# A change to a kernel

A Trainium2 kernel in raw Bass. Each change is traced through the code before it is run; then its result is given, and at the end why.

## The inputs

The reference program's inputs, by name, type and shape:

~~~text
L0_attn_x: float32 [4, 1024, 1024]
L0_attn_Wq: float32 [1024, 1024]
L0_attn_Wk: float32 [256, 1024]
L0_attn_Wv: float32 [256, 1024]
L0_attn_Wo: float32 [1024, 1024]
L0_ffn_in_gamma: float32 [1024]
L0_ffn_in_beta: float32 [1024]
L0_ffn_agg_w: float32 [1024, 1024]
L0_ffn_agg_b: float32 [1024]
L0_ffn_pn_gamma: float32 [1024]
L0_ffn_pn_beta: float32 [1024]
L0_ffn_d1_w: float32 [1024, 4096]
L0_ffn_d1_b: float32 [4096]
L0_ffn_d2_w: float32 [4096, 1024]
L0_ffn_d2_b: float32 [1024]
L0_ffn_bc_w: float32 [1024, 1024]
L0_ffn_bc_b: float32 [1024]
L0_ffn_gate_w: float32 [1024, 1024]
L0_ffn_gate_b: float32 [1024]
L0_ffn_out_gamma: float32 [1024]
L0_ffn_out_beta: float32 [1024]
~~~

## The kernel

This version passes the check below. Parts that the changes do not touch are left out, as marked.

~~~python
from contextlib import ExitStack
import concourse.bass as bass
from concourse import mybir
F32 = mybir.dt.float32
F32R = mybir.dt.float32r
ACT = mybir.ActivationFunctionType
ALU = mybir.AluOpType
AX = mybir.AxisListType
P = 128
B, T, C = 4, 1024, 1024
HEADS, KV, HS = 16, 4, 64
WINDOW, SINK = 512, 4
HID = 4096
KB = C // P
TB = T // P
HB = HID // P
BANK = 512
WB = WINDOW // P
WIDE = (WB + 1) * P
NEG = -3.0e38
SCALE = HS ** -0.5
# ... lines 22 to 29 left out
COLS = 32
# ... lines 31 to 39 left out
class LayerNormStats:
    def __init__(self, stats_done, var_done, rstd_done, eps_added, wait_over):
        self.wait_over = wait_over
        self.stats_done, self.var_done = stats_done, var_done
        self.rstd_done, self.eps_added = rstd_done, eps_added
def ln_statistics(dve, ln, n, src, rows, st, mv):
    for half in range(2):
        last = dve.bn_stats(st[0:rows, half, :], src[:, half * BANK:(half + 1) * BANK])
    last.then_inc(ln.stats_done, 1)
    dve.wait_ge(ln.stats_done, n + 1)
    dve.sem_inc(ln.wait_over, 1)
    dve.bn_aggr(mv[0:rows, :], st[0:rows, :, :]).then_inc(ln.var_done, 1)
def ln_rstd(pool, ln, n, mv, rstd, rows, eps, minus_half):
    pool.wait_ge(ln.var_done, n + 1)
    pool.tensor_tensor(rstd[0:rows, 1:2], mv[0:rows, 1:2], eps[0:rows, :], ALU.add).then_inc(ln.eps_added, 1)
    pool.wait_ge(ln.eps_added, n + 1)
    pool.tensor_tensor(rstd[0:rows, 0:1], rstd[0:rows, 1:2], minus_half[0:rows, :],
                       ALU.pow).then_inc(ln.rstd_done, 1)
def ln_apply(dve, ln, n, dst, src, mv, rstd, rows):
    dve.wait_ge(ln.rstd_done, n + 1)
    return dve.tensor_scalar(dst, src, mv[0:rows, 0:1], rstd[0:rows, 0:1], ALU.subtract, ALU.mult)
# ... lines 61 to 91 left out
def attend(nc, shared, y_stored, WT, Y, BC, XS, x, gate_w, Wq, Wk, Wv, in_gamma, in_beta, agg_w, agg_b, pn_gamma, pn_beta, d1_w, d1_b, d2_w, d2_b,
           bc_w, bc_b):
    with ExitStack() as ctx:
        def sb(name, shape, dt=F32):
            return ctx.enter_context(nc.sbuf_tensor(name, shape, dt))
        def ps(name, cols):
            return ctx.enter_context(nc.psum_tensor(name, [P, cols], F32))
        def sem(name):
            return ctx.enter_context(nc.semaphore(name))
        WIDTH = WIDE + SINK
        SINKS = GROUP * SINK
        x_hi, x_lo, w, ident = shared
        k_hi = sb("k_hi", [P, K_TILES, TB, P + SINK], F32R)
        k_lo = sb("k_lo", [P, K_TILES, TB, P + SINK], F32R)
        v = sb("v", [P, 3, TB, 2, HS])
        q = sb("q", [P, GROUP, T], F32R)
        q_hi, q_lo = q[:, 0:GROUP // 2, :], q[:, GROUP // 2:GROUP, :]
        probs = sb("probs", [P, 2 * GROUP, WIDTH])
        xn = [sb(f"xn{t}", [P, C])[:, :] for t in range(2)]
        pt = sb("pt", [P, PT_SLOTS, GROUP, P])
        mask = sb("mask", [P, WIDTH])
        mask4 = sb("mask4", [P, WIDE])
        y = [sb(f"y{n}", [P, 2 * P]) for n in range(2)]
        neg_max, row_sum, inv_sum = (sb(n, [P, 2 * GROUP]) for n in ("neg_max", "row_sum", "inv_sum"))
        fold = sb("fold", [P, 2, B])
        st = [sb(f"st{s}", [P, 2, 6]) for s in range(2)]
        mv = [sb(f"mv{s}", [P, 2]) for s in range(2)]
        rstd = [sb(f"rstd{s}", [P, 2]) for s in range(2)]
        eps_x, eps_ffn, minus_half = sb("eps_x", [P, 1]), sb("eps_ffn", [P, 1]), sb("minus_half", [P, 1])
        fw = [sb(f"fw{s}", [P, 4 * BANK]) for s in range(2)]
        rows = sb("rows", [P, BANK])
        small_rows = sb("small_rows", [P, C + KV * HS])
        thought = small_rows[0:B, 0:C]
        t_rows = small_rows[COLS:COLS + B, 0:C]
        bias_rows = small_rows[64:64 + B, 0:C]
        pt_sink = [small_rows[96:96 + SINKS, BANK * n:BANK * n + BANK].rearrange("p (h q) -> p h q", h=GROUP)
                   for n in range(2)]
        v_sink = small_rows[96:96 + SINKS, C:C + KV * HS].rearrange("p (g d) -> p g d", d=HS)
        own_head = sb("own_head", [SINKS, GROUP])
        sink_cols = [sb(f"sink_cols{n}", [P, GROUP, SINK]) for n in range(2)]
        affine = sb("affine", [P, 4, KB])
        d1_bias_rows = sb("d1_bias_rows", [P, HB, B])
        h_pre = sb("h_pre", [P, HB, B])
        cols = sb("cols", [P, HB * B + COLS - B])
        cols_view = cols[:, 0:HB * B].rearrange("p (k b) -> p k b", b=B)
        probs_flat, pt_flat = probs[:, :, :].rearrange("p s n -> p (s n)"), pt[:, :, :, :].rearrange("p s h q -> p (s h q)")
        first_raw = [probs_flat[:, C * i:C * i + C] for i in range(5)]
        first_x = xn + [pt_flat[:, C * i:C * i + C] for i in range(3)]
        vec_rows = y[0][0:4 * KB + HB, 0:P]
# ... lines 141 to 143 left out
        f_ps = o_ps
        f_cols = f_ps[:, 0:KB * B]
        small_loaded, bias_loaded, last_loaded = sem("small_loaded"), sem("bias_loaded"), sem("last_loaded")
        x_loaded = [sem(f"x_loaded{s}") for s in range(2)]
        first_x_loaded = [sem(f"first_x{s}") for s in range(5)]
        first_raw_loaded = [sem(f"first_raw{s}") for s in range(5)]
        raw_loaded = [sem(f"raw_loaded{s}") for s in range(2)]
        w_loaded = [sem(f"w_loaded{s}") for s in range(2)]
        kw_loaded = sem("kw_loaded")
        w_stored = [sem(f"w_stored{s}") for s in range(3)]
        vec_turned, vec_ready = sem("vec_turned"), sem("vec_ready")
        fw_loaded = [sem(f"fw_loaded{s}") for s in range(2)]
        raw_gate_loaded = [sem(f"raw_gate{n}") for n in range(2)]
        gate_high, gate_split, ahead_loaded = sem("gate_high"), sem("gate_split"), sem("ahead_loaded")
        bc_stored, xs_stored = sem("bc_stored"), sem("xs_stored")
# ... lines 159 to 164 stand in the diff
        x_full, x_high, x_taken = sem("x_full"), sem("x_high"), sem("x_taken")
        scores_ready, masked, exp_done = sem("scores_ready"), sem("masked"), sem("exp_done")
        inv_ready, normed = sem("inv_ready"), sem("normed")
        turned, pt_ready, pv_done, y_ready = sem("turned"), sem("pt_ready"), sem("pv_done"), sem("y_ready")
        fw_used, rows_ready, f_turned = sem("fw_used"), sem("rows_ready"), sem("f_turned")
        summed = sem("summed")
        t_rows_ready, cols_ready = sem("t_rows_ready"), sem("cols_ready")
        hid_turned, hid_ready, gelu_done = sem("hid_turned"), sem("hid_ready"), sem("gelu_done")
        folded, biased, thought_ready = sem("folded"), sem("biased"), sem("thought_ready")
        last_normed, rows_zeroed = sem("last_normed"), sem("rows_zeroed")
        AGG_TILES = 4
        D1_TILES, D2_TILES = 16, 16
        STEP_TILES = D1_TILES + D2_TILES
        BC0 = AGG_TILES + B * STEP_TILES
        FW_ALL = BC0 + AGG_TILES
        d1_view = d1_w.rearrange("(k p) (c n) -> c k p n", p=P, c=2)
        pairs_of = [m.rearrange("(k two p) n -> k p two n", two=2, p=P) for m in (agg_w, d2_w, bc_w)]
        def fw_source(n):
            if n < AGG_TILES:
# ... lines 184 to 186 left out
            t = (n - AGG_TILES) % STEP_TILES
            if t < D1_TILES:
                return d1_view[t // KB, t % KB]
# ... lines 190 to 199 left out
        HIDDEN_AT = [{2 + KB: 0, 2 + D1_TILES: 1}] * (B - 1) + [{2 + KB: 0, D1_TILES - 1: 1}]
# ... lines 201 to 204 left out
        STEPS = 3 * KB
# ... lines 206 to 233 left out
        FIRST = (V0, V0 + 1, K0, 0, 1)
# ... lines 235 to 237 left out
        ORDER = [("w", t, half) for t in FIRST[0:2] for half in range(2)]
        for t in range(TB + 1):
# ... lines 240 to 243 left out
            if t == 1:
                ORDER += [("w", FIRST[2], half) for half in range(2)]
            if t == 5:
                ORDER.append(("k", 0, 0))
        ORDER += [("w", t, half) for t in FIRST[3:] for half in range(2)]
# ... lines 249 to 262 left out
        def weight_rows(t):
            if t < K0:
                return [Wq[bass.ts(head_of(t // 2, t % 2, half), HS), :] for half in range(2)]
            W, row = (Wk, t - K0) if t < V0 else (Wv, t - V0)
            return [W[bass.ts(2 * row + half, HS), :] for half in range(2)]
        def stores_before(t):
            return t // 2 + 1 if t < K0 else t - K0
        def turned_in(b, s):
            if b == 0 and s in LATER:
                return "w", LATER[s]
            if b + 1 < B and 0 <= s - TURN0 < TB:
                return "x", b + 1, s - TURN0
            return None
        def turned_no(item):
            return LATER_NO[item[1]] if item[0] == "w" else len(LATER) + TB * (item[1] - 1) + item[2]
        def x_in(b, t):
            return xn[t % 2] if b else first_x[t % 5]
        def x_bank(u, half):
            return t_ps[(turns_before(u - 1) + min(turns_of((u - 1) % TB), 2) + half) % 2][:, :]
        def x_half(b, n):
            return 2 * len(LATER) + 2 * TB * (b - 1) + n
# ... lines 284 to 292 stand in the diff
                def fw_load(n):
                    if n >= FW_ALL:
                        return
                    if n >= 2:
                        sp.wait_ge(fw_used, n - 1)
                    two = n < AGG_TILES or n >= BC0 or (n - AGG_TILES) % STEP_TILES >= D1_TILES
                    dst = fw[n % 2][:, :].rearrange("p (two n) -> p two n", two=2) if two else fw[n % 2][:, :]
                    sp.dma_start(dst, fw_source(n)).then_inc(fw_loaded[n % 2], 16)
                def v_weights(slot):
                    sp.wait_ge(w_stored[slot], 16 * (KV + 1))
                    sp.dma_start(w[:, slot, :].bitcast(F32), WT[V0 + slot, :, :]).then_inc(w_loaded[slot], 16)
                def q_weights(g, slot):
                    sp.dma_start(w[:, slot, :].bitcast(F32), WT[2 * g + slot, :, :]).then_inc(w_loaded[slot], 16)
                def k_weights(m):
                    sp.wait_ge(w_stored[2], 32)
                    sp.dma_start(w[:, 2, :].bitcast(F32), WT[K0 + m, :, :]).then_inc(kw_loaded, 16)
                def store_weights(t):
                    slot = weight_slot(t)
                    if t in FIRST:
# ... lines 312 to 347 left out
                for t in range(2):
                    sp.dma_start(x_in(0, t), x[0, bass.ts(t, P), :]).then_inc(first_x_loaded[t], 16)
                sp.wait_ge(rows_zeroed, 1)
                sp.dma_start(thought, x[:, T - 1, :]).then_inc(last_loaded, 16)
                sp.dma_start(bias_rows, agg_b.partition_broadcast(B)).then_inc(bias_loaded, 16)
                for n, vec in enumerate((in_gamma, in_beta, pn_gamma, pn_beta)):
                    sp.dma_start(vec_rows[KB * n:KB * n + KB, :], vec.rearrange("(k p) -> k p", p=P)).then_inc(small_loaded, 16)
                sp.dma_start(vec_rows[4 * KB:4 * KB + HB, :], d1_b.rearrange("(k p) -> k p", p=P)).then_inc(small_loaded, 16)
                wait_made("x", 0, 1)
                sp.dma_start(x_in(0, 5), x[0, bass.ts(5, P), :]).then_inc(first_x_loaded[0], 16)
# ... lines 358 to 360 left out
                sp.dma_start(x_in(0, 6), x[0, bass.ts(6, P), :]).then_inc(first_x_loaded[1], 16)
                for i in (3, 4):
                    for half, rows_of in enumerate(weight_rows(FIRST[i])):
                        sp.dma_start(first_raw[i][bass.ts(half, HS), :], rows_of).then_inc(first_raw_loaded[i], 16)
                for t in FIRST[0:3]:
                    store_weights(t)
                for n in range(2, AGG_TILES + 2):
# ... lines 368 to 380 left out
                for t in FIRST[3:]:
                    store_weights(t)
                n = AGG_TILES + 2
                for b in range(B):
                    for s in range(UNITS):
# ... lines 386 to 402 left out
                        if b == B - 1:
# ... lines 404 to 411 left out
                            for k in GATE_AT.get(s, ()):
                                if k + 2 < KB:
# ... lines 414 to 433 left out
                for half in range(2):
                    sp.dma_start(BC[:, half, :], t_rows).then_inc(bc_stored, 16)
# ... lines 436 to 438 left out
            def _(pool):
                pool.memset(ident[:, :], 0.0)
                pool.memset(eps_x[:, :], EPS_X)
                pool.memset(eps_ffn[:, :], EPS_FFN)
                pool.memset(minus_half[:, :], -0.5)
# ... lines 444 to 464 left out
                                       base=SINK - 1, pattern=[[SINK, GROUP]], channel_multiplier=-1
                                       ).then_inc(own_ready, 1)
                def load_x(b, t):
                    if b == 0:
                        if t >= 5:
                            pool.wait_ge(j_full, NUMBER["x", 0, 2 * (t - 5) + 1] + 1)
                        pool.dma_start(x_in(0, t), x[0, bass.ts(t, P), :]).then_inc(first_x_loaded[t % 5], 16)
                        return
                    if t >= 2:
                        pool.wait_ge(x_full, x_half(b, 2 * (t - 2) + 1) + 1)
                    elif b == 1:
                        pool.wait_ge(x_full, 2 * (len(LATER) - 2 + t) + 2)
                    else:
                        pool.wait_ge(x_full, x_half(b - 1, 2 * (TB - 2 + t) + 1) + 1)
                    pool.dma_start(x_in(b, t), x[b, bass.ts(t, P), :]).then_inc(x_loaded[t % 2], 16)
# ... lines 480 to 486 stand in the diff
                    pool.wait_ge(j_taken, NUMBER["k", b, 2 * m] + 1)
                    for k in (k_hi, k_lo):
                        for block_no in range(WB + 1, TB):
                            last = pool.tensor_copy(k[:, m, block_no, P:P + SINK], k[:, m, 0, 0:SINK])
                    last.then_inc(k_sink_ready, 1)
                def v_sinks(b):
                    pool.wait_ge(j_taken, NUMBER["v", b, 0] + 1)
                    if b:
                        pool.wait_ge(pv_done, UNITS * b)
                    for head in range(GROUP):
                        pool.dma_start(v_sink[SINK * head:SINK * head + SINK, :, :].rearrange("p (m g) d -> p m g d", g=2),
                                       v_parts(b, 0)[0:SINK]).then_inc(v_sink_ready, 16)
                def pack_sinks(u):
                    slots = slice(GROUP * (u % 2), GROUP * (u % 2) + GROUP)
                    pool.wait_ge(normed, GROUP * u + GROUP)
                    if u >= 2:
                        pool.wait_ge(turned, turns_before(u - 1))
                    pool.tensor_copy(sink_cols[u % 2][:, :, :], probs[:, slots, WIDE:WIDE + SINK]
# ... lines 505 to 516 stand in the diff
                for b in range(B):
                    for s in range(UNITS):
                        if s == 0 and b:
                            thought_rstd(b)
                        if s == 2:
                            v_sinks(b)
                        if s == 8:
                            k_sinks(b, 1)
                        if b + 1 < B:
                            if s == 27:
                                k_sinks(b + 1, 0)
                            if 0 <= s - TURN0 + 1 < TB:
                                x_rstd(b + 1, s - TURN0 + 1)
                            if 0 <= s - TURN0 + 2 < TB:
                                load_x(b + 1, s - TURN0 + 2)
                        if has_sink(unit_of(s)[1]):
                            pack_sinks(UNITS * b + s)
            @block.scalar
            def _(act):
                def copy_rows(tiles):
                    act.wait_ge(fw_used, tiles)
                    act.activation(rows[:, :], f_ps[:, :], ACT.Copy).then_inc(rows_ready, 1)
                def take_high(kind, b, n):
                    made = (kind, b, n)
                    bank = bank_of(made)
                    act.wait_ge(j_full, NUMBER[made] + 1)
                    if kind == "w":
                        if b < K0:
                            act.wait_ge(w_stored[weight_slot(b)], 16)
                        dst, src = w[:, weight_slot(b), bass.ts(n, BANK)], bank
                    elif kind == "x":
                        t, half = divmod(n, 2)
                        dst, src = x_hi[:, 4 * half:4 * half + 4, bass.ts(t, P)], bank.rearrange("p (k n) -> p k n", n=P)
                    elif kind == "v":
                        dst = v_parts(b, n)
                        src = bank[:, KV * HS:2 * KV * HS].rearrange("p (m g d) -> p m g d", m=2, g=2)
                    elif kind == "k":
                        m, ch = divmod(n, 2)
                        dst, src = k_hi[:, m, 4 * ch:4 * ch + 4, 0:P], bank.rearrange("p (k n) -> p k n", n=P)
                    else:
                        dst, src = q_hi[:, n % 2, bass.ts(n // 2 % 2, BANK)], bank
                    act.activation(dst, src, ACT.Copy).then_inc(j_hi, 1)
                def turned_high(u, item, half):
                    act.wait_ge(x_full, 2 * turned_no(item) + half + 1)
                    if item[0] == "w":
                        t = item[1]
                        act.wait_ge(w_stored[weight_slot(t)], 16 * stores_before(t))
                        dst, src = w[:, weight_slot(t), bass.ts(half, BANK)], x_bank(u, half)
                    else:
# ... lines 566 to 568 left out
                        dst = x_hi[:, 4 * half:4 * half + 4, bass.ts(t, P)]
                        src = x_bank(u, half).rearrange("p (k n) -> p k n", n=P)
                    act.activation(dst, src, ACT.Copy).then_inc(x_high, 1)
# ... lines 572 to 579 left out
                def exponentials(b, s, head):
# ... lines 581 to 585 left out
                    act.activation(probs[:, slot, 0:width], probs[:, slot, 0:width], ACT.Exp,
                                   bias=neg_max[:, slot:slot + 1], scale=-1.0,
                                   accum_out=row_sum[:, slot:slot + 1]).then_inc(exp_done, 1)
                def step(b, s):
# ... lines 590 to 592 left out
                    def take_place(i):
                        if found[i] and found[i][4] == STEPS:
                            take_high(*found[i][:3])
# ... lines 596 to 606 left out
                    take_place(1)
                    for i in range(4, n):
                        take_turned(u - 1, i)
                    exponentials(b, s, 3)
                    take_place(2)
                    take_place(3)
                    if b == B - 1:
                        for k in GATE_AT.get(s, ()):
                            act.wait_ge(j_full, NUMBER["q", B - 1, 4 * KV - 1] + 1)
                            act.wait_ge(xs_stored, 32 * TB * B)
                            act.wait_ge(raw_gate_loaded[k % 2], 16 * (k // 2) + 16)
                            act.activation(x_hi[:, k, :], xn[k % 2], ACT.Copy).then_inc(gate_high, 1)
                    if HIDDEN_AT[b].get(s) == 1:
                        act.wait_ge(hid_ready, 2 * b + 2)
                        act.activation(cols_view, h_pre[:, :, :], ACT.Gelu).then_inc(gelu_done, 1)
# ... lines 622 to 634 stand in the diff
                        take_high("w", FIRST[2], 0)
                        take_high("w", FIRST[2], 1)
                    if t == 5:
                        take_high("k", 0, 0)
                copy_rows(AGG_TILES)
                for t in FIRST[3:]:
                    take_high("w", t, 0)
                    take_high("w", t, 1)
                take_high("k", 0, 1)
                take_high("q", 0, 0)
                take_high("q", 0, 1)
                for b in range(B):
                    for s in range(UNITS):
                        step(b, s)
                for i in range(WB + 1):
                    take_turned(UNITS * B - 1, i)
            @block.tensor
            def _(pe):
                pe.wait_ge(ident_ready, 1)
                pe.wait_ge(fold_ready, 1)
                def turn_rows(n):
                    pe.wait_ge(t_rows_ready, n + 1)
                    if n > 1:
                        pe.wait_ge(y_ready, UNITS * (n - 1) if n <= B else UNITS * (B - 1) + TURN_AT - 1)
                    for k in range(KB):
# ... lines 660 to 662 left out
                def ffn_tile(n, first, start, stop):
                    pe.wait_ge(fw_loaded[n % 2], 16 * (n // 2) + 16)
                    for j in range(4):
                        last = pe.matmul(f_ps[COLS * j:COLS * j + COLS, :], cols[:, B * first[j]:B * first[j] + COLS],
                                         fw[n % 2][:, bass.ts(j, BANK)], start=start, stop=stop)
                    last.then_inc(fw_used, 1)
                def square_tile(n, k, tiles):
                    ffn_tile(n, (2 * k, 2 * k, 2 * k + 1, 2 * k + 1), k == 0, k == tiles - 1)
                def fold_rows(n):
# ... lines 672 to 676 left out
                    for ch in range(2):
                        last = pe.matmul(f_ps[COLS * ch:COLS * ch + B, :], fold[:, ch, :], rows[:, :], start=True, stop=True)
# ... lines 679 to 685 left out
                def turn(b, n):
                    t, half = divmod(n, 2)
                    wait_bank(("x", b, n))
                    pe.wait_ge(xn_ready, TB * b + t + 1)
                    for c in range(4):
                        last = pe.transpose(bank_of(("x", b, n))[:, bass.ts(c, P)], x_in(b, t)[:, bass.ts(4 * half + c, P)],
                                            ident[:, :])
                    last.then_inc(j_full, 1)
                def turn_weights(i):
                    t = FIRST[i]
# ... lines 696 to 702 left out
                def turn_vectors():
                    pe.wait_ge(small_loaded, 16 * 5)
                    pe.transpose(f_ps[:, 0:4 * KB + HB], vec_rows, ident[0:4 * KB + HB, 0:4 * KB + HB]
                                 ).then_inc(vec_turned, 1)
                def turn_later(u, item):
# ... lines 708 to 711 left out
                    else:
                        _, b, t = item
                        src = x_in(b, t)
                        pe.wait_ge(xn_ready, TB * b + t + 1)
# ... lines 716 to 728 left out
                def v_proj(b, t):
# ... lines 730 to 737 left out
                    for c in range(KB):
                        for xs, parts in ((x_hi, 2), (x_lo, 1)):
                            last = pe.matmul(bank_of(("v", b, t))[:, 0:parts * KV * HS], xs[:, c, bass.ts(t, P)],
                                             both[:, 0:parts, :, bass.ts(c, P)],
                                             start=(c == 0 and xs is x_hi), stop=(c == KB - 1 and xs is x_lo))
                    last.then_inc(j_full, 1)
                def proj(kind, b, n, a, z):
                    slot, ch = (n % 2, n // 2 % 2) if kind == "q" else (2, n % 2)
                    if a == 0:
# ... lines 747 to 749 left out
                        if b == 0 and t in FIRST:
# ... lines 751 to 857 left out
                def turn_hidden(b, s, half):
# ... lines 859 to 861 left out
                    for i in range(4):
                        last = pe.matmul(f_ps[:, 4 * B * i:4 * B * i + 4 * B], rows[:, bass.ts(i, P)], spread,
                                         start=True, stop=True)
                    last.then_inc(hid_turned, 1)
                def ffn_step(b, s):
# ... lines 867 to 870 left out
                    for t in TILES_AT[b][s]:
                        n = AGG_TILES + STEP_TILES * b + t
                        first, last = t == TILES_AT[b][s][0], t == TILES_AT[b][s][-1]
                        if t < D1_TILES:
                            if t == 0:
                                pe.wait_ge(cols_ready, 2 + b)
                            k = t % KB
# ... lines 878 to 911 left out
                        turn_hidden(b, s, HIDDEN_AT[b][s])
                    ffn_step(b, s)
                    scores(b, s, 1)
                    turn_two(2)
                    fill(1)
                    turn_two(4)
                    fill(2)
                    if u:
                        values(u - 1)
                    fill(3)
                turn_weights(0)
                turn_weights(1)
                for t in range(TB + 1):
                    if t < TB:
                        turn(0, 2 * t)
# ... lines 927 to 943 stand in the diff
                        fold_rows(0)
                turn_weights(3)
                turn_weights(4)
                proj("k", 0, 1, 0, STEPS)
                turn_rows(1)
                proj("q", 0, 0, 0, STEPS)
                proj("q", 0, 1, 0, STEPS)
                for b in range(B):
                    for s in range(UNITS):
                        step(b, s)
                for i in range(WB + 2):
                    turn_probs(UNITS * B - 1, i)
                values(UNITS * B - 1)
            @block.vector
            def _(dve):
# ... lines 959 to 964 left out
                def scale_cols(gamma, n):
                    dve.wait_ge(f_turned, n + 1)
                    for k in range(KB):
                        last = dve.tensor_scalar(cols_view[:, k, :], f_cols[:, B * k:B * k + B],
                                                 affine[:, gamma, k:k + 1], affine[:, gamma + 1, k:k + 1],
                                                 ALU.mult, ALU.add)
                    last.then_inc(cols_ready, 1)
                def add_rows(n, dst, carry):
                    dve.wait_ge(folded, n + 1)
                    for ch in range(2):
                        part = bass.ts(ch, BANK)
                        out = dst[:, part] if carry is None else rows[COLS * ch:COLS * ch + B, :]
                        last = dve.tensor_tensor(out, f_ps[COLS * ch:COLS * ch + B, :], bias_rows[:, part], ALU.add)
                        if carry is None:
                            last.then_inc(thought_ready, 1)
                    if carry is not None:
                        last.then_inc(biased, 1)
                        dve.wait_ge(biased, n)
                        for ch in range(2):
                            part = bass.ts(ch, BANK)
                            dve.tensor_tensor(dst[:, part], carry[:, part], rows[COLS * ch:COLS * ch + B, :],
                                              ALU.add).then_inc(thought_ready, 1)
                def stats(b, t):
                    if b:
# ... lines 989 to 994 stand in the diff
                             ).then_inc(xn_ready, 1)
                def take_low(kind, b, n):
                    made = (kind, b, n)
                    bank = bank_of(made)
                    dve.wait_ge(j_hi, NUMBER[made] + 1)
                    if kind == "v":
                        dst = v_parts(b, n)
                        dve.tensor_tensor(dst, bank[:, 0:KV * HS].rearrange("p (m g d) -> p m g d", m=2, g=2), dst,
                                          ALU.add).then_inc(j_taken, 1)
                        return
                    if kind == "w":
                        if b < K0:
                            dve.wait_ge(w_stored[weight_slot(b)], 16)
                        dst, hi = w[:, weight_slot(b), C + BANK * n:C + BANK * n + BANK], w[:, weight_slot(b), bass.ts(n, BANK)]
                        src = bank
                    elif kind == "x":
                        t, half = divmod(n, 2)
                        at = (slice(None), slice(4 * half, 4 * half + 4), bass.ts(t, P))
                        dst, hi, src = x_lo[at], x_hi[at], bank.rearrange("p (k n) -> p k n", n=P)
                    elif kind == "k":
                        m, ch = divmod(n, 2)
                        at = (slice(None), m, slice(4 * ch, 4 * ch + 4), slice(0, P))
                        dst, hi, src = k_lo[at], k_hi[at], bank.rearrange("p (k n) -> p k n", n=P)
                    else:
                        at = (slice(None), n % 2, bass.ts(n // 2 % 2, BANK))
                        dst, hi, src = q_lo[at], q_hi[at], bank
                    dve.tensor_tensor(dst, src, hi.bitcast(F32), ALU.subtract).then_inc(j_taken, 1)
                def turned_low(u, item, half):
                    dve.wait_ge(x_high, 2 * turned_no(item) + half + 1)
                    if item[0] == "w":
                        t = item[1]
                        dve.wait_ge(w_stored[weight_slot(t)], 16 * stores_before(t))
                        dst = w[:, weight_slot(t), C + BANK * half:C + BANK * half + BANK]
                        src, hi = x_bank(u, half), w[:, weight_slot(t), bass.ts(half, BANK)]
                    else:
# ... lines 1030 to 1033 left out
                        dst, src, hi = x_lo[at], x_bank(u, half).rearrange("p (k n) -> p k n", n=P), x_hi[at]
                    dve.tensor_tensor(dst, src, hi.bitcast(F32), ALU.subtract).then_inc(x_taken, 1)
                def mask_scores(b, s, head):
# ... lines 1037 to 1045 left out
                    dve.tensor_tensor_reduce(out=probs[:, slot, 0:width], in0=s_ps[head % 2][:, 0:width], in1=m,
                                             scale=-SCALE, scalar=-NEG, op0=ALU.add, op1=ALU.min,
# ... lines 1048 to 1053 left out
                def divide(b, s, head):
# ... lines 1055 to 1060 left out
                    dve.tensor_scalar(probs[:, slot, 0:width], probs[:, slot, 0:width], inv_sum[:, slot:slot + 1], None,
                                      ALU.mult).then_inc(normed, 1)
# ... lines 1063 to 1067 left out
                def take_sinks(u):
# ... lines 1069 to 1074 left out
                    dve.tensor_tensor(pt_sink[u % 2],
                                      t_ps[n % 2][0:SINKS, 0:P].unsqueeze(1).to_broadcast([SINKS, GROUP, P]),
                                      own_head[:, :].unsqueeze(2).to_broadcast([SINKS, GROUP, P]),
                                      ALU.mult).then_inc(sinks_out, 1)
                def add_hidden(b, half):
                    n = 16 * half
                    dve.wait_ge(hid_turned, 2 * b + half + 1)
                    if b == 0 and half == 0:
                        dve.wait_ge(vec_ready, 1)
                    dve.tensor_tensor(h_pre[:, n:n + 16, :].rearrange("p (j i) r -> p j i r", i=4),
                                      f_ps[:, 0:16 * B].rearrange("p (i j r) -> p j i r", j=4, r=B),
                                      d1_bias_rows[:, n:n + 16, :].rearrange("p (j i) r -> p j i r", i=4),
                                      ALU.add).then_inc(hid_ready, 1)
                def add_sums(b, s):
                    n, group = TILES_AT[b][s][-1], (0, KB, D1_TILES, STEP_TILES)
                    dve.wait_ge(fw_used, AGG_TILES + STEP_TILES * b + n + 1)
                    if sums_before(b, s):
                        dve.wait_ge(summed, sums_before(b, s))
                    if TILES_AT[b][s][0] in group:
                        if TILES_AT[b][s][0] in (0, STEP_TILES):
                            dve.wait_ge(folded, 1 + b + (TILES_AT[b][s][0] == STEP_TILES))
                        last = dve.tensor_copy(rows[:, :], f_ps[:, :])
                    else:
                        last = dve.tensor_tensor(rows[:, :], f_ps[:, :], rows[:, :], ALU.add)
                    last.then_inc(summed, 1)
                    if n in (KB - 1, D1_TILES - 1, STEP_TILES - 1, STEP_TILES + AGG_TILES - 1):
                        dve.wait_ge(summed, sums_before(b, s) + 1)
                        dve.sem_inc(rows_ready, 1)
                def think(b):
                    n = Q_LNS + LNS * b + TB
                    dve.wait_ge(thought_ready, 2 + 2 * b)
                    ln_statistics(dve, ln, n, thought, B, st[0], mv[0])
                def apply_thought(b):
                    ln_apply(dve, ln, Q_LNS + LNS * b + TB, t_rows, thought, mv[0], rstd[0], B
                             ).then_inc(t_rows_ready, 1)
                def step(b, s):
# ... lines 1111 to 1120 left out
                    if b and s == 0:
                        if b == 1:
                            dve.wait_ge(bias_loaded, 32)
                        add_rows(b, thought, thought)
# ... lines 1125 to 1131 left out
                    if b == B - 1 and s == FOLD_AT:
                        add_rows(B, thought, thought)
                        dve.wait_ge(thought_ready, 2 + 2 * B)
                        dve.tensor_copy(t_rows, thought).then_inc(t_rows_ready, 1)
                    if b == B - 1 and s == TURN_AT:
                        dve.wait_ge(f_turned, 2 + B)
                        dve.tensor_copy(cols_view[:, 0:KB, :], f_cols.rearrange("p (k b) -> p k b", b=B)
                                        ).then_inc(cols_ready, 1)
                    if b == B - 1 and s == BC_FOLD_AT:
                        dve.wait_ge(bias_loaded, 48)
                        add_rows(1 + B, t_rows, None)
# ... lines 1143 to 1153 left out
                    take_place(1)
                    if u and has_sink((u - 1) % TB):
                        take_sinks(u - 1)
                    invert(b, s, 1)
                    divide(b, s, 2)
                    divide(b, s, 3)
                    if ahead is not None:
                        normalise(b + 1, ahead)
                    if b and s == 0:
                        apply_thought(b)
                    take_place(2)
                    take_place(3)
                    if b == B - 1:
                        for k in GATE_AT.get(s, ()):
                            dve.wait_ge(gate_high, k + 1)
# ... lines 1169 to 1174 stand in the diff
                dve.wait_ge(filled, 1)
                stats(0, 0)
# ... lines 1177 to 1206 stand in the diff
                        take_low("v", 0, t - 2)
                    if t == 2:
# ... lines 1209 to 1214 stand in the diff
                        take_low("k", 0, 0)
                take_low("v", 0, TB - 1)
                dve.wait_ge(bias_loaded, 16)
                add_rows(0, thought, None)
                think(0)
                for t in FIRST[3:]:
                    take_low("w", t, 0)
                    take_low("w", t, 1)
                apply_thought(0)
                take_low("k", 0, 1)
                scale_cols(2, 1)
                take_low("q", 0, 0)
                take_low("q", 0, 1)
                for b in range(B):
                    for s in range(UNITS):
# ... lines 1230 to 1233 left out
def finish(nc, shared, y_stored, Wo, Y, BC, XS, x, gate_b, out_gamma, out_beta, out):
    TILES = B * TB
    with ExitStack() as ctx:
        def sb(name, shape, dt=F32):
            return ctx.enter_context(nc.sbuf_tensor(name, shape, dt))
        def ps(name):
            return ctx.enter_context(nc.psum_tensor(name, [P, C], F32))
        def sem(name):
            return ctx.enter_context(nc.semaphore(name))
        wo = sb("wo", [P, O_TILES, 2, KB, P], F32R)
        g_hi, g_lo, operands, ident = shared
        gate_bias, gamma, beta, bc = (sb(n, [P, C]) for n in ("gate_bias", "gamma", "beta", "bc"))
        xt = [sb(f"b_x{s}", [P, C]) for s in range(2)]
        xn = [sb(f"b_xn{s}", [P, C]) for s in range(2)]
        yt = [sb(f"b_y{s}", [P, C]) for s in range(2)]
# ... lines 1249 to 1251 left out
        a, res = sb("b_a", [P, C]), sb("b_res", [P, C])
        eps_x, eps_ffn, minus_half = sb("b_eps_x", [P, 1]), sb("b_eps_ffn", [P, 1]), sb("b_minus_half", [P, 1])
        st = [sb(f"b_st{s}", [P, 2, 6]) for s in range(2)]
        mv = [sb(f"b_mv{s}", [P, 2]) for s in range(2)]
        rstd = [sb(f"b_rstd{s}", [P, 2]) for s in range(2)]
# ... lines 1257 to 1269 left out
        ln = LayerNormStats(sem("b_ln_stats"), sem("b_ln_var"), sem("b_ln_rstd"), sem("b_ln_eps"), sem("b_ln_wait_over"))
        xn_ready = sem("b_xn_ready")
# ... lines 1272 to 1300 left out
        with nc.Block() as block:
            @block.sync
            def _(sp):
# ... lines 1304 to 1320 left out
                for dst, vec in ((gamma, out_gamma), (beta, out_beta)):
                    sp.dma_start(dst[:, :], vec.partition_broadcast(P)).then_inc(vec_loaded, 16)
# ... lines 1323 to 1342 left out
            def _(pool):
                pool.memset(eps_x[:, :], EPS_X)
                pool.memset(eps_ffn[:, :], EPS_FFN)
                pool.memset(minus_half[:, :], -0.5).then_inc(filled, 1)
                pool.wait_ge(filled, 1)
                ln_rstd(pool, ln, 0, mv[0], rstd[0], P, eps_x, minus_half)
                def body(t, s, pair, group):
                    if follows(t, 1):
                        ln_rstd(pool, ln, post_no(t) - 1, mv[1 - s], rstd[1 - s], P, eps_x, minus_half)
                    ln_rstd(pool, ln, post_no(t), mv[s], rstd[s], P, eps_ffn, minus_half)
                tiles(pool, body)
            @block.scalar
            def _(act):
# ... lines 1356 to 1358 left out
                def hi_part(dst, src, ready):
                    act.activation(dst[:, :, :].rearrange("p k n -> p (k n)"), src[:, :], ACT.Copy).then_inc(ready, 1)
# ... lines 1361 to 1374 left out
            def _(pe):
                def products(out_, hi, lo, w_hi, w_lo, blocks=range(KB)):
                    for c in blocks:
                        for lhs, rhs in ((hi, w_hi), (hi, w_lo), (lo, w_hi)):
                            for half in range(2):
                                last = pe.matmul(out_[:, bass.ts(half, BANK)], lhs[:, c, :], rhs(c, half),
                                                 start=(c == 0 and lhs is hi and rhs is w_hi),
                                                 stop=(c == KB - 1 and lhs is lo))
# ... lines 1383 to 1388 left out
                def gate(t, s, blocks=range(KB)):
                    return products(gate_ps[s], x_hi[s], x_lo[s], parts[0], parts[1], blocks)
                for n in range(O_TILES):
# ... lines 1392 to 1398 left out
                    for c in range(KB):
# ... lines 1400 to 1412 left out
            def _(dve):
                start_counted(dve, res_ready, gated, y_lo_ready, mixed, z_ready)
                def apply_input(n, s):
                    ln_apply(dve, ln, n, xn[s][:, :], xt[s][:, :], mv[s], rstd[s], P).then_inc(xn_ready, 1)
                dve.wait_ge(x_loaded[0], 16)
                ln_statistics(dve, ln, 0, xt[0], P, st[0], mv[0])
# ... lines 1419 to 1423 left out
                def lo_part(dst, src, hi, hi_ready, n, ready):
                    dve.wait_ge(hi_ready, n)
                    dve.tensor_tensor(dst[:, :, :].rearrange("p k n -> p (k n)"), src[:, :],
# ... lines 1427 to 1430 left out
                def body(t, s, pair, group):
# ... lines 1432 to 1435 left out
                    if follows(t, 1):
                        dve.wait_ge(x_loaded[1 - s], 16 * (pair + (s == 1)) + 16)
                        ln_statistics(dve, ln, n - 1, xt[1 - s], P, st[1 - s], mv[1 - s])
# ... lines 1439 to 1441 left out
                    dve.tensor_tensor(a[:, :], a[:, :], bc[:, :], ALU.mult).then_inc(mixed, 1)
# ... lines 1443 to 1447 left out
                    ln_statistics(dve, ln, n, a, P, st[s], mv[s])
                    ln_apply(dve, ln, n, a[:, :], a[:, :], mv[s], rstd[s], P).then_inc(normed, 1)
                    dve.wait_ge(normed, t + 1)
                    dve.tensor_tensor(a[:, :], a[:, :], gamma[:, :], ALU.mult).then_inc(scaled, 1)
# ... lines 1452 to 1454 left out
                    dve.tensor_tensor(a[:, :], a[:, :], res[:, :], ALU.mult).then_inc(silu_done, 1)
                    dve.wait_ge(silu_done, t + 1)
                    dve.wait_ge(out_done, t + 1)
                    dve.tensor_tensor(a[:, :], out_ps[:, :], a[:, :], ALU.mult).then_inc(gated, 1)
# ... lines 1459 to 1463 left out
def program(nc, x, Wq, Wk, Wv, Wo, in_gamma, in_beta, agg_w, agg_b, pn_gamma, pn_beta, d1_w, d1_b, d2_w, d2_b,
            bc_w, bc_b, gate_w, gate_b, out_gamma, out_beta, out):
    WT = nc.dram_tensor("WT", (O0, P, 2 * C), F32, kind="Internal").ap()
    Y = nc.dram_tensor("Y", (B * TB, P, KB, P), F32, kind="Internal").ap()
    BC = nc.dram_tensor("BC", (B, 2, C), F32, kind="Internal").ap()
    XS = nc.dram_tensor("XS", (B * TB, 2, P, KB * P), F32, kind="Internal").ap()
    with ExitStack() as ctx:
        shared = [ctx.enter_context(nc.sbuf_tensor(name, shape, F32R))
                  for name, shape in (("x_hi", [P, KB, T]), ("x_lo", [P, KB, T]), ("w", [P, 3, 2 * C]))]
# ... lines 1473 to 1500 left out
~~~

## The check

Each version is built for the chip and then run in the instruction-level simulator with its race detector on. The run must end, and the outputs must be finite and agree with the reference within bounds. A version can fail by a data race, a semaphore race, a deadlock, NaN or inf, wrong values, a read of memory that it has not written, or a refusal by the build. The simulator fills memory that was never written with NaN and refuses most reads of bytes that still belong to an earlier tile.

## Change 1, to the kernel above

~~~diff
--- before.py
+++ after.py
@@ -159,6 +159,7 @@
         filled, masks_ready, ident_ready, fold_ready = (sem("filled"), sem("masks_ready"), sem("ident_ready"),
                                                         sem("fold_ready"))
         ln = LayerNormStats(sem("ln_stats"), sem("ln_var"), sem("ln_rstd"), sem("ln_eps"), sem("ln_wait_over"))
+        shift_ready = sem("shift_ready")
         xn_ready, k_sink_ready, v_sink_ready = sem("xn_ready"), sem("k_sink_r"), sem("v_sink_r")
         own_ready, sinks_packed, sinks_out = sem("own_ready"), sem("sinks_packed"), sem("sinks_out")
         j_full, j_hi, j_taken = sem("j_full"), sem("j_hi"), sem("j_taken")
@@ -284,9 +285,9 @@
         def v_parts(b, t):
             return v[:, 0:2 + b % 2:1 + b % 2, t, :, :]
         Q_LNS, LNS = 2, TB + 1
-        FIRST_LNS = (2, 4)
+        FIRST_LNS = (4, 6)
         def x_ln(b, t):
-            return t + (t >= 2) + (t >= 3) if b == 0 else Q_LNS + LNS * b + t
+            return t + (t >= 4) + (t >= 5) if b == 0 else Q_LNS + LNS * b + t
         with nc.Block() as block:
             @block.sync
             def _(sp):
@@ -480,7 +481,13 @@
                 for t in range(2, 5):
                     load_x(0, t)
                 def x_rstd(b, t):
+                    if b == 0 and t >= 2:
+                        pool.wait_ge(xn_ready, t - 1)
                     ln_rstd(pool, ln, x_ln(b, t), mv[t % 2], rstd[t % 2], P, eps_x, minus_half)
+                    if b == 0:
+                        pool.wait_ge(ln.rstd_done, x_ln(b, t) + 1)
+                        pool.tensor_scalar(rstd[t % 2][:, 1:2], mv[t % 2][:, 0:1], rstd[t % 2][:, 0:1], -1.0,
+                                           ALU.mult, ALU.mult).then_inc(shift_ready, 1)
                 def thought_rstd(b):
                     ln_rstd(pool, ln, Q_LNS + LNS * b + TB, mv[0], rstd[0], B, eps_ffn, minus_half)
                 def k_sinks(b, m):
@@ -505,12 +512,13 @@
                                      ).then_inc(sinks_packed, 1)
                 for t in range(TB):
                     x_rstd(0, t)
-                    if t == 1:
-                        ln_rstd(pool, ln, FIRST_LNS[0], mv[0], rstd[0], B, eps_x, minus_half)
-                    if t == 2:
-                        ln_rstd(pool, ln, FIRST_LNS[1], mv[1], rstd[1], B, eps_ffn, minus_half)
                     if t == 3:
                         load_x(0, 7)
+                        pool.wait_ge(xn_ready, 3)
+                        ln_rstd(pool, ln, FIRST_LNS[0], mv[0], rstd[0], B, eps_x, minus_half)
+                    if t == 4:
+                        pool.wait_ge(xn_ready, 4)
+                        ln_rstd(pool, ln, FIRST_LNS[1], mv[1], rstd[1], B, eps_ffn, minus_half)
                 build_masks()
                 thought_rstd(0)
                 k_sinks(0, 0)
@@ -622,13 +630,20 @@
                 for i in range(3):
                     act.dma_start(first_raw[i], (Wv[0:P, :], Wv[P:2 * P, :], Wk[0:P, :])[i]
                                   ).then_inc(first_raw_loaded[i], 16)
-                for t in FIRST[0:2]:
-                    take_high("w", t, 0)
-                    take_high("w", t, 1)
+                def normalise(t):
+                    act.wait_ge(shift_ready, t + 1)
+                    act.activation(x_in(0, t), x_in(0, t), ACT.Identity, scale=rstd[t % 2][:, 0:1],
+                                   bias=rstd[t % 2][:, 1:2]).then_inc(xn_ready, 1)
+                for t in range(2):
+                    take_high("w", FIRST[t], 0)
+                    take_high("w", FIRST[t], 1)
+                    normalise(t)
                 for t in range(TB + 1):
                     if t < TB:
                         take_high("x", 0, 2 * t)
                         take_high("x", 0, 2 * t + 1)
+                    if 1 <= t < TB - 1:
+                        normalise(t + 1)
                     if t >= 1:
                         take_high("v", 0, t - 1)
                     if t == 1:
@@ -927,17 +942,17 @@
                         turn(0, 2 * t + 1)
                     if t == 1:
                         turn_vectors()
-                    if t == 3:
+                    if t == 5:
                         pe.wait_ge(vec_ready, 1)
                         turn_rows(0)
                     if t >= 1:
                         v_proj(0, t - 1)
                     if t == 1:
                         turn_weights(2)
-                    if 4 <= t < 4 + AGG_TILES:
-                        if t == 4:
+                    for n in {6: (0,), 7: (1,), 8: (2, 3)}.get(t, ()):
+                        if n == 0:
                             pe.wait_ge(cols_ready, 1)
-                        square_tile(t - 4, t - 4, AGG_TILES)
+                        square_tile(n, n, AGG_TILES)
                     if t == 5:
                         proj("k", 0, 0, 0, STEPS)
                     if t == TB:
@@ -989,6 +1004,8 @@
                         dve.wait_ge(x_loaded[t % 2], 16 * (4 * (b - 1) + t // 2) + 16)
                     else:
                         dve.wait_ge(first_x_loaded[t % 5], 16 * (t // 5) + 16)
+                        if t >= 2:
+                            dve.wait_ge(shift_ready, t - 1)
                     ln_statistics(dve, ln, x_ln(b, t), x_in(b, t), P, st[t % 2], mv[t % 2])
                 def normalise(b, t):
                     ln_apply(dve, ln, x_ln(b, t), x_in(b, t), x_in(b, t), mv[t % 2], rstd[t % 2], P
@@ -1169,6 +1186,7 @@
                             dve.tensor_tensor(x_lo[:, k, :], xn[k % 2], x_hi[:, k, :].bitcast(F32),
                                               ALU.subtract).then_inc(gate_split, 1)
                 def first_thought(n):
+                    dve.wait_ge(shift_ready, 3 + n)
                     ln_statistics(dve, ln, FIRST_LNS[n], thought, B, st[n], mv[n])
                 def apply_first(n, dst, done):
                     ln_apply(dve, ln, FIRST_LNS[n], dst, thought, mv[n], rstd[n], B).then_inc(done, 1)
@@ -1177,30 +1195,13 @@
                 take_low("w", FIRST[0], 0)
                 take_low("w", FIRST[0], 1)
                 for t in range(TB + 1):
-                    if t < TB:
-                        normalise(0, t)
                     if t == 0:
                         stats(0, 1)
                         take_low("w", FIRST[1], 0)
                         take_low("w", FIRST[1], 1)
-                    if t == 1:
-                        dve.wait_ge(last_loaded, 16)
-                        first_thought(0)
-                    if t == 2:
-                        dve.wait_ge(last_normed, 1)
-                        first_thought(1)
                     if t >= 1:
                         take_low("x", 0, 2 * t - 2)
                         take_low("x", 0, 2 * t - 1)
-                    if t == 1:
-                        apply_first(0, thought, last_normed)
-                        dve.wait_ge(vec_turned, 1)
-                        dve.tensor_copy(affine[:, :, :].rearrange("p n k -> p (n k)"), f_ps[:, 0:4 * KB])
-                        for row in range(B):
-                            last = dve.tensor_copy(d1_bias_rows[:, :, row], f_ps[:, 4 * KB:4 * KB + HB])
-                        last.then_inc(vec_ready, 1)
-                    if t == 2:
-                        apply_first(1, t_rows, t_rows_ready)
                     if 1 <= t < TB - 1:
                         stats(0, t + 1)
                     if t >= 2:
@@ -1209,6 +1210,19 @@
                         take_low("w", FIRST[2], 0)
                         take_low("w", FIRST[2], 1)
                     if t == 3:
+                        dve.wait_ge(last_loaded, 16)
+                        first_thought(0)
+                        dve.wait_ge(vec_turned, 1)
+                        dve.tensor_copy(affine[:, :, :].rearrange("p n k -> p (n k)"), f_ps[:, 0:4 * KB])
+                        for row in range(B):
+                            last = dve.tensor_copy(d1_bias_rows[:, :, row], f_ps[:, 4 * KB:4 * KB + HB])
+                        last.then_inc(vec_ready, 1)
+                        apply_first(0, thought, last_normed)
+                    if t == 4:
+                        dve.wait_ge(last_normed, 1)
+                        first_thought(1)
+                    if t == 5:
+                        apply_first(1, t_rows, t_rows_ready)
                         dve.wait_ge(vec_ready, 1)
                         scale_cols(0, 0)
                     if t == 6:
~~~

### Trace

1. The diff, hunk by hunk.
   - New semaphore `shift_ready`.
   - `FIRST_LNS` (2,4) becomes (4,6), and `x_ln(0,t)` becomes `t + (t >= 4) + (t >= 5)`.
   - Pool `x_rstd`, b=0: a wait on `xn_ready`, a wait on `ln.rstd_done`, and a product of mean, rstd and -1 into `rstd[t%2][:,1:2]`, incrementing `shift_ready`.
   - Pool loop: the two thought `ln_rstd` calls move to t=3 (after tile 3) and t=4 (after tile 4).
   - Scalar: `normalise(t)` by Identity in place on `x_in(0,t)`, incrementing `xn_ready`.
   - Tensor: `turn_rows(0)` at t=5; aggregate tiles at t=6, 7 and 8.
   - Vector `stats`: a wait `shift_ready >= t-1` for b=0, t>=2.
   - Vector `first_thought`: a wait `shift_ready >= 3+n`.
   - Vector loop: `normalise(0,t)` removed; both thought norms and the `affine` copies move to the tail of iterations 3, 4 and 5.

2. Pool arithmetic. `tensor_scalar(rstd[:,1:2], mv[:,0:1], rstd[:,0:1], -1.0, mult, mult)` gives -mean*rstd. The bias form `x*rstd + (-mean*rstd)` is the layer norm. All operands are SBUF, fp32, [P,1]. The write to column 1 follows the `pow` that reads column 1, and `pool.wait_ge(ln.rstd_done, x_ln+1)` stands between them. The wait covers the read of column 0 too.

3. Does reuse of `rstd[t%2]` outrun the scalar engine? For tile 2, Pool waits `xn_ready >= 1`, which Identity of tile 0 supplies after reading both columns of `rstd[0]`. For tile 7 it waits for 6, that is, tiles 0 to 5. The thought uses of `rstd[0]` wait for 3 (tile 2 done) and of `rstd[1]` for 4 (tile 3 done). These close by count.

4. Does reuse of `mv[t%2]` outrun Pool? `stats(0,2)` waits `shift_ready >= 1`, met once Pool has read `mv[0]` for tile 0. `stats(0,3)` waits for 2. The pairing of x tiles closes.

5. Scalar in-place write of `x_in(0,t)`: the earlier reader is `bn_stats`. Its completion feeds `stats_done`, then `bn_aggr` and `var_done`, then Pool, then `shift_ready >= t+1`. The data load is covered through the same chain, since the Vector engine waits `first_x_loaded`. Tensor transposes wait `xn_ready >= t+1`. The Trainium skill's page "ScalarE: Activation LUTs" says that ACTIVATE computes func(scale*in+bias) with scale and bias allowed as [128,1] operands, so the operand form is legal.

6. First trips, for a cycle between engines. Scalar: w0 highs, `normalise(0)`, w1 highs, `normalise(1)`. Vector: `stats(0,0)` precedes the w0 lows and `stats(0,1)` precedes the w1 lows. Tensor turns both weights first, then tile 0. At t=1, scalar `normalise(2)` needs `shift_ready >= 3`. That needs `stats(0,2)`, which follows the x0 lows, whose highs were issued at scalar t=0. No cycle there. At t=2, `normalise(3)` needs `stats(0,3)`, which follows the x1 lows, whose highs came at scalar t=1. This also moves on.

7. LN numbering. `x_ln(0,·)` for t=0..7 is 0,1,2,3,5,7,8,9. Thoughts are 4 and 6, and `think(0)` is 2+0+8 = 10. The set 0..10 is complete with no duplicate. Pool's order: x0, x1, x2, x3 (n=3), thought (n=4), x4 (n=5), thought (n=6), x5 (n=7), and so on. Pool's order is ascending.

8. Does the Vector engine issue its statistics in the same order? Loop body order: the t==0 part; `take_low("x", ...)`; `if 1 <= t < TB - 1: stats(0, t + 1)`; `take_low("v", ...)`; the t==2 weights; then `if t == 3: ... first_thought(0)`. Issue sequence:
   - before the loop: `stats(0,0)`, n=0
   - t=0: `stats(0,1)`, n=1
   - t=1: `stats(0,2)`, n=2
   - t=2: `stats(0,3)`, n=3
   - t=3: `stats(0,4)`, n=5, and only later in that iteration `first_thought(0)`, n=4
   - t=4: `stats(0,5)`, n=7, then `first_thought(1)`, n=6.

   The Vector order is thus 0,1,2,3,5,4,7,6, which disagrees with the ascending numbers.

9. What does the disagreement do? `ln_statistics` has `last.then_inc(ln.stats_done, 1)` followed by `dve.wait_ge(ln.stats_done, n + 1)`. Each call adds one. After n=0..3 the value is 4. In `stats(0,4)`, `first_x_loaded[4] >= 16` is met by the load from `load_x(0,4)`, and `shift_ready >= 3` is met by tiles 0 to 2. The two `bn_stats` run and the value becomes 5. The wait then asks for n+1 = 6. The sixth increment comes from `first_thought(0)`, later in the same Vector queue. A queue stalled on its own later instruction cannot advance.

10. Could another place supply the increment? In the printed code `stats_done` is incremented only in `ln_statistics`, called only by the Vector engine; the `finish` stage has its own `b_ln_stats`. Unprinted lines 959 to 964 open the Vector block, but nothing printed shows an extra count, and the old order matched: old numbers were x0=0, x1=1, thought=2, x2=3, thought=4, x3=5, and the old loop called `first_thought(0)` and `first_thought(1)` before `stats(0,t+1)` of the same iteration. The old scheme was ascending with one increment per call.

11. The other engines at that point. Pool finishes tile 3 and waits at `ln_rstd` n=4 for `var_done >= 5`, but only four `bn_aggr` have completed. Scalar passes tile 3's highs, then waits in `normalise(4)` for `shift_ready >= 5`, which stays at 4. Tensor soon lacks `xn_ready` for tile 4. All queues stop.

12. Remaining places, briefly. The `affine` copies now follow `first_thought(0)` and read `f_ps` after `vec_turned`; Tensor's first other use of `f_ps`, `turn_rows(0)`, waits `vec_ready` at t=5, so those bytes are held. Aggregate tiles n=0,1,2,3 run at t=6,7,8,8, before `fold_rows(0)` at t=TB; each is issued once and in order. `apply_first(1)` at t=5 precedes `scale_cols(0, 0)`, and `turn_rows(0)` stands in Tensor's t=5, so that order is not a cycle.

13. Weighing. The x-tile handoffs through `shift_ready` and `xn_ready` hold. The fault at the fifth statistics call does not depend on timing: the Vector engine waits for 6 with 5 counted and the sixth behind it in its own queue. No race was found on the path before it. The forecast is a deadlock in `attend`, in Vector iteration t=3.

Verdict before the run: it deadlocks (chance of passing: 3 in 100).

### Result

The version deadlocked.

~~~text
DeadlockException: Deadlock detected!
simulate(): machine quiescent with 27 timeline(s) still parked — deadlock:
  core 0 I-1021: parked on SemWait { wait: SyncWait { sync_type: semaphore, id: 141, ant_name: Some("ln_var"), wait_mode: sem_ge_imm, wait_value: Some(5), wait_reg: None }, receive_overhead_ns: 35 }
  core 0 I-1508: parked on SemWait { wait: SyncWait { sync_type: semaphore, id: 145, ant_name: Some("shift_ready"), wait_mode: sem_ge_imm, wait_value: Some(5), wait_reg: None }, receive_overhead_ns: 8 }
[cut]
~~~

## Trying a fix

Steps 8 and 9 found the fault. Step 11 matches the message: `ln_var` >= 5 is Pool's wait for number 4, `shift_ready` >= 5 Scalar's for tile 4; the rest is cut. Each thought's statistics must precede `stats(0, t + 1)`, as `FIRST_LNS`, Pool's order and `3 + n` assume.

~~~diff
--- before.py
+++ after.py
@@ -1203,4 +1203,12 @@
                         take_low("x", 0, 2 * t - 2)
                         take_low("x", 0, 2 * t - 1)
+                    if t == 3:
+                        dve.wait_ge(last_loaded, 16)
+                        first_thought(0)
+                        apply_first(0, thought, last_normed)
+                    if t == 4:
+                        dve.wait_ge(last_normed, 1)
+                        first_thought(1)
+                        apply_first(1, t_rows, t_rows_ready)
                     if 1 <= t < TB - 1:
                         stats(0, t + 1)
@@ -1211,6 +1219,4 @@
                         take_low("w", FIRST[2], 1)
                     if t == 3:
-                        dve.wait_ge(last_loaded, 16)
-                        first_thought(0)
                         dve.wait_ge(vec_turned, 1)
                         dve.tensor_copy(affine[:, :, :].rearrange("p n k -> p (n k)"), f_ps[:, 0:4 * KB])
@@ -1218,10 +1224,5 @@
                             last = dve.tensor_copy(d1_bias_rows[:, :, row], f_ps[:, 4 * KB:4 * KB + HB])
                         last.then_inc(vec_ready, 1)
-                        apply_first(0, thought, last_normed)
-                    if t == 4:
-                        dve.wait_ge(last_normed, 1)
-                        first_thought(1)
                     if t == 5:
-                        apply_first(1, t_rows, t_rows_ready)
                         dve.wait_ge(vec_ready, 1)
                         scale_cols(0, 0)
~~~

Vector now issues 0 to 9 in ascending order, as Pool does. Both `apply_first` calls precede the next x statistics: tile 4 reuses `mv[0]` and tile 5 reuses `mv[1]`, so leaving the second at t=5 would overwrite it. Pool's thought work needs `xn_ready` 3 and 4, supplied by Scalar at t=1 and t=2, so no cycle appears. The remaining risk is a hidden fault in left-out lines or in the late aggregate tiles. Chance of passing: 85 in 100.

The patched version passed the check.

The run confirms ascending Vector calls and both early applies; the patched version was not run on a chip. It cures the fault and keeps the Scalar normalise, the later thoughts and their numbers. It gives up an overlap: each `apply_first` now stands directly behind `first_thought`, so Vector waits there for Pool with neither the `affine` copies nor `take_low` work between. No run tested the move of `apply_first(1)` alone.

## Why change 1 failed

The rule comes from the code: `ln_statistics` adds one to `stats_done` and then waits for `n + 1`, so its calls must be issued in ascending n. Before the change, `first_thought` and `apply_first` both stood ahead of the same iteration's `stats(0, t + 1)`, which kept the order and protected the shared slots. A chip would hang too (not run): the Trainium skill's PSUM page calls the VectorE queue strict FIFO.

The trace in hindsight. Steps 8 and 9 decided it. Step 3's "These close by count" is true of the scalar engine's reads, which are all it asks about, but it misses a Vector read of the same buffer. In the failing order, Pool's tile 4 write to `rstd[0]` waits for `xn_ready` >= 3 and `var_done` >= 6, and neither covers the read in `apply_first(0)`. Step 13, "The x-tile handoffs through `shift_ready` and `xn_ready` hold", is false in that order: `first_thought(0)` writes `mv[0]` after `shift_ready` >= 3, while Pool has read tile 4's `mv[0]` only at 5. Both hazards lie behind the deadlock and were not run. The patched version lacks them by order: `apply_first(0)` precedes `stats(0, 4)`, and the sixth `var_done` now comes from that later call. Step 10 left the unprinted opening lines open; the result agrees that they add no count.

To carry over. When calls that wait on a running count are renumbered or moved, list their issue order on the incrementing engine beside their numbers. Then recheck each shared buffer for every reader, including the apply step on another engine.
